# A change to a kernel

A Trainium2 kernel in raw Bass. Each change is traced through the code before it is run; then its result is given, and at the end why.

## The inputs

From the reference program:

~~~python
kernel_name = 'mk_flamingo_gated_d1_seqx_r4_7d5304'
~~~

The reference program's inputs, by name, type and shape:

~~~text
x: float32 [16, 128, 256]
ctx_1024: float32 [16, 128, 256]
g_xattn: float32 [1]
g_ffn: float32 [1]
L0_xattn_Wq: float32 [256, 256]
L0_xattn_Wk: float32 [256, 256]
L0_xattn_Wv: float32 [256, 256]
L0_xattn_Wo: float32 [256, 256]
L0_xattn_bo: float32 [256]
L0_ffn_controller: float32 [256, 32, 4]
L0_ffn_f1: float32 [256, 32, 4, 32]
L0_ffn_bias: float32 [32, 4, 32]
L0_ffn_f2: float32 [32, 4, 32, 256]
~~~

## The kernel

This version passes the check below. Parts that the changes do not touch are left out, as marked.

~~~python
from contextlib import ExitStack
import concourse.bass as bass
from concourse import mybir
F32 = mybir.dt.float32
F32R = mybir.dt.float32r
I32 = mybir.dt.int32
BF16 = mybir.dt.bfloat16
ALU = mybir.AluOpType
ACT = mybir.ActivationFunctionType
AX_X = mybir.AxisListType.X
P = 128
NB = 16
E = 256
KH = E // P
H = 16
D = E // H
HC = 4
NC = H // HC
DP = 32
VP = 3 * D
NE, NS, F = 32, 4, 32
SLOTS = NE * NS
T = 32
NG = P // T
GROUPS = NB * NG
RING = 4
XCHUNKS = ((0, 2), (2, 4), (4, 8), (8, 12), (12, 16))
EPS = 1e-5
RSQRT_SEED = float(0x5F3759DF)
NEG = -(2.0 ** 100)
def build(nc, x, ctxT, wattn, gbo, ctrl, wexp, constf, out):
    with ExitStack() as ctx:
        def sb(name, shape, dt=F32):
            return ctx.enter_context(nc.sbuf_tensor(name, shape, dt))
        def sem(name):
            return ctx.enter_context(nc.semaphore(name))
        bank = [ctx.enter_context(nc.psum_tensor(f"bank{i}", [P, 512], F32)) for i in range(8)]
# ... lines 38 to 53 left out
        ctrl_sb = sb("ctrl_sb", [P, KH, SLOTS])
        xs = sb("xs", [P, NB, E])
        stats = sb("stats", [P, NB, 6])
        mv = sb("mv", [P, NB, 2])
        ve = sb("ve", [P, NB])
        rs = sb("rs", [P, NB])
        nt = sb("nt", [P, NB])
        warm = sb("warm", [P, 1])
        xn = sb("xn", [P, 4, E])
# ... lines 63 to 85 left out
        wx = sb("wx", [P, RING, KH * P + E + 1])
        xe = sb("xe", [P, 2, KH, NS, GROUPS])
        hb = sb("hb", [P, 2, NS, GROUPS])
        yg = sb("yg", [P, 2, KH, NG, SLOTS])
        pg = sb("pg", [P, 2, P])
        ys = sb("ys", [P, 2, NG, E])
        x_loaded = [sem(f"x_loaded{i}") for i in range(len(XCHUNKS))]
        consts_loaded = sem("consts_loaded")
        maskb_ready = sem("maskb_ready")
        small_loaded = sem("small_loaded")
        gates_loaded = sem("gates_loaded")
        w_loaded = [sem(f"w_loaded{i}") for i in range(4)]
        ctx_loaded = [sem(f"ctx_loaded{i}") for i in range(2)]
        wx_loaded = [sem(f"wx_loaded{i}") for i in range(RING)]
        stored = sem("stored")
        zeroed = sem("zeroed")
        above_ready = sem("above_ready")
        w_high = sem("w_high")
        w_ready = sem("w_ready")
        dve_step = sem("dve_step")
        pool_step = sem("pool_step")
        act_warm = sem("act_warm")
        stats_ready = sem("stats_ready")
        rs_ready = sem("rs_ready")
        stats2_ready = sem("stats2_ready")
        rs2_ready = sem("rs2_ready")
        tanh_ready = sem("tanh_ready")
        bo_ready = sem("bo_ready")
        xn_ready = sem("xn_ready")
        xT_done = sem("xT_done")
        xT_ready = sem("xT_ready")
        c_high = sem("c_high")
# ... lines 118 to 159 left out
        yT_done = sem("yT_done")
        ys_ready = sem("ys_ready")
        c_done = sem("c_done")
        yo_ready = sem("yo_ready")
        BS, BT, BO, BK, BQ, BY = bank[0:2], bank[2], bank[3:5], bank[5], bank[6], bank[7]
        XQ = BQ[:, E:2 * E]
        def rstd(engine, link, lo, hi, fused=False):
            m, q, v, y, t = mv[:, lo:hi, 0], mv[:, lo:hi, 1], ve[:, lo:hi], rs[:, lo:hi], nt[:, lo:hi]
            engine.tensor_tensor(m, stats[:, lo:hi, 1], stats[:, lo:hi, 4], ALU.add)
            engine.tensor_tensor(q, stats[:, lo:hi, 1], stats[:, lo:hi, 4], ALU.subtract)
            link(engine.tensor_tensor(v, stats[:, lo:hi, 2], stats[:, lo:hi, 5], ALU.add))
            engine.tensor_scalar(m, m, 0.5, None, ALU.mult)
            engine.tensor_scalar(v, v, 1.0 / E, EPS, ALU.mult, ALU.add)
            link(engine.tensor_tensor(q, q, q, ALU.mult))
            if fused:
                link(engine.scalar_tensor_tensor(v, q, 0.25, v, ALU.mult, ALU.add))
            else:
                link(engine.tensor_scalar(q, q, 0.25, None, ALU.mult))
                link(engine.tensor_tensor(v, q, v, ALU.add))
            engine.tensor_scalar(y.bitcast(I32), v.bitcast(I32), -0.5, RSQRT_SEED, ALU.mult, ALU.add)
            link(engine.tensor_scalar(q, v, -0.5, None, ALU.mult))
            for step in range(3):
                link(engine.tensor_tensor(t, q, y, ALU.mult))
                link(engine.tensor_tensor(t, t, y, ALU.mult))
                if fused:
                    last = engine.scalar_tensor_tensor(y, t, 1.5, y, ALU.add, ALU.mult)
                else:
                    link(engine.tensor_scalar(t, t, 1.5, None, ALU.add))
                    last = engine.tensor_tensor(y, t, y, ALU.mult)
                if step < 2:
                    link(last)
            return last
        block = ctx.enter_context(nc.Block())
        @block.sync
        def _(sp):
            sp.dma_start(cT[:, 0], ctxT[0]).then_inc(ctx_loaded[0], 16)
            for i, (lo, hi) in enumerate(XCHUNKS):
                sp.dma_start(xs[:, lo:hi, :], x[lo:hi].rearrange("b s e -> s b e")).then_inc(x_loaded[i], 16)
                if i == 0:
                    sp.dma_start(cT[:, 1], ctxT[1]).then_inc(ctx_loaded[1], 16)
            sp.dma_start(ctrl_sb[:, :, :], ctrl).then_inc(small_loaded, 16)
            for r in range(RING):
                sp.dma_start(wx[:, r], wexp[r]).then_inc(wx_loaded[r], 16)
            with sp.Fori(1, NB // 2) as i:
                b = i * 2
                for k in range(2):
                    sp.wait_ge(c_ready, b + (k - 1))
                    sp.wait_ge(k_done, b + (k - 1))
                    sp.dma_start(cT[:, k], ctxT[b + k]).then_inc(ctx_loaded[k], 16)
            with sp.Fori(1, NE // RING) as i:
                e = i * RING
                for r in range(RING):
                    sp.wait_ge(e_done, e + (r - RING + 1))
                    sp.dma_start(wx[:, r], wexp[e + r]).then_inc(wx_loaded[r], 16)
            with sp.Fori(0, NB // 2) as i:
                b = i * 2
                for k in range(2):
                    sp.wait_ge(yo_ready, b + (k + 1))
                    sp.dma_start(out[b + k], xs[:, b + k, :]).then_inc(stored, 16)
            sp.wait_ge(stored, 16 * NB)
        @block.gpsimd
        def _(pool):
# ... lines 222 to 228 left out
            def split_context(k, n):
                pool.wait_ge(c_high, n)
                pool.tensor_tensor(cTl[:, k], cT[:, k], cTh[:, k].bitcast(F32), ALU.subtract).then_inc(c_ready, 1)
            def bias_x(b):
                pool.wait_ge(xn_ready, b + 1)
                pool.tensor_tensor(xs[:, b, :], xs[:, b, :], bo_sb[:, :], ALU.add).then_inc(xb_ready, 1)
            steps = [0]
            def link(ins):
                steps[0] += 1
                ins.then_inc(pool_step, 1)
                pool.wait_ge(pool_step, steps[0])
            def rstd_of_load(i):
                pool.wait_ge(stats_ready, i)
                rstd(pool, link, *XCHUNKS[i]).then_inc(rs_ready, 1)
            def rstd_of_rows(lo, hi):
                pool.wait_ge(stats2_ready, hi)
                rstd(pool, link, lo, hi).then_inc(rs2_ready, 1)
            def attend(b, k, first=False, final=False):
                for c in range(NC):
                    pool.wait_ge(p_ready, b * NC + (c + 1))
                    pool.wait_ge(rsum_ready, b * NC + (c + 1))
                    pool.tensor_tensor(pr[:, c % 2], pr[:, c % 2],
                                       rsum[:, c * HC:(c + 1) * HC, None].to_broadcast([P, HC, P]), ALU.mult)\
                        .then_inc(pn_ready, 1)
                    if c == 0 and not first and not final:
                        split_context(1 - k, b + 2)
                    if c == 1 and not final:
                        bias_x(b + 1)
            for k in range(2):
                split_context(k, k + 1)
            rstd_of_load(1)
            pool.wait_ge(bo_ready, 1)
            bias_x(0)
            attend(0, 0, first=True)
            rstd_of_load(2)
            attend(1, 1)
            rstd_of_load(3)
            attend(2, 0)
            rstd_of_load(4)
            with pool.Fori(1, NB // 2 - 1) as i:
                b = i * 2 + 1
                attend(b, 1)
                attend(b + 1, 0)
            rstd_of_rows(0, NB - 4)
            attend(NB - 1, 1, final=True)
            def split_rows(b, k4):
                pool.wait_ge(rh_ready, b + 1)
                pool.tensor_tensor(rl[:, k4], xn[:, k4], rh[:, k4].bitcast(F32), ALU.subtract).then_inc(rl_ready, 1)
            def keep_perm(b, k):
                pool.wait_ge(perm_ready, b + 1)
                pool.tensor_copy(permT[:, b, :], pc[:, k, :]).then_inc(permT_kept, 1)
            rstd_of_rows(NB - 4, NB)
            for b in range(2):
                split_rows(b, b)
            with pool.Fori(0, NB // 4 - 1) as i:
                b = i * 4
                for k4 in range(4):
                    split_rows(b + (k4 + 2), (k4 + 2) % 4)
# ... lines 287 to 292 left out
            for k in range(2):
                pool.tensor_copy(pg[:, k, :], permT[:, k, :]).then_inc(pg_ready, 1)
            with pool.Fori(1, NB // 2) as i:
                b = i * 2
                for k in range(2):
# ... lines 298 to 300 left out
        def _(pe):
            def transpose_x(b, k):
                for h in range(KH):
                    last = pe.transpose(XQ[:, h * P:(h + 1) * P], xn[:, k, h * P:(h + 1) * P], ident)
                last.then_inc(xT_done, 1)
            def project(dst, weight, src, done):
                for o in range(KH):
                    for i in range(KH):
                        last = pe.matmul(dst[:, o * P:(o + 1) * P], weight[:, i, o * P:(o + 1) * P],
                                         src[:, i, :], start=(i == 0), stop=(i == KH - 1))
                last.then_inc(done, 1)
            def project_rows(dst, high, low, m, done):
                parts = [(src[:, i, :], wt[:, m, i, :])
                         for i in range(KH) for src, wt in ((high, wh), (low, wh), (high, wl))]
                for q, (stationary, moving) in enumerate(parts):
                    last = pe.matmul(dst[:, 0:E], stationary, moving, start=(q == 0), stop=(q == len(parts) - 1))
                last.then_inc(done, 1)
            def scores(k, c):
                bs = BS[c % 2][:, :].rearrange("p (h t) -> p h t", h=HC)
                for j in range(P // DP):
                    r = slice(j * DP, (j + 1) * DP)
                    pe.matmul(bs[r, :, r], identb[:, r], causal, start=True, stop=False,
                              tile_position=(0, j * DP), skip_group_check=True)
                for j in range(P // DP):
                    r = slice(j * DP, (j + 1) * DP)
                    last = pe.matmul(bs[r, :, 0:(j + 1) * DP], qz[:, k, c // 2, c % 2, r],
                                     kd[:, k, c // 2, :, 0:(j + 1) * DP], start=False, stop=True,
                                     tile_position=(0, j * DP), skip_group_check=True)
                last.then_inc(s_done, 1)
            def transpose_p(c):
                for j in range(HC):
                    last = pe.transpose(BT[:, j * P:(j + 1) * P], pr[:, c % 2, j, :], ident)
                last.then_inc(pT_done, 1)
            def weigh_v(k, c):
                odd = c % 2
                o = (c // 2) * P
                for j in range(HC):
                    last = pe.matmul(BO[k][j * DP:(j + 1) * DP, o:o + P], va[:, k, c * HC + j, D * (1 - odd):][:, 0:DP],
                                     pT[:, c % 2, j * P:(j + 1) * P], start=(odd == 0), stop=(odd == 1),
                                     tile_position=(0, j * DP), skip_group_check=True)
                last.then_inc(av_done, 1)
            def attend(b, k, first=False, second=False, third=False, final=False):
                for c in range(NC):
                    n = b * NC + c
                    if c == 0:
                        pe.wait_ge(q_ready, b + 1)
                        pe.wait_ge(k_ready, b + 1)
                    if not first or c >= 2:
                        pe.wait_ge(p_ready, n - 1)
                    scores(k, c)
                    if not first or c == 3:
                        if c == 0 or c == 3:
                            pe.wait_ge(pT_ready_dve, 2 * b + (0 if c == 0 else 1))
                        else:
                            pe.wait_ge(pT_ready_act, 2 * b + (c - 2))
                        if c == 3:
                            pe.wait_ge(v_ready, b + 1)
                            if not first and not second:
                                pe.wait_ge(onTl_ready, b - 1)
                        weigh_v(k if c == 3 else 1 - k, (c - 3) % NC)
                    if not first or c >= 2:
                        pe.wait_ge(pn_ready, n - 1)
                        transpose_p((c - 2) % NC)
                    if c == 0 and not final:
                        pe.wait_ge(c_high, b + 2)
                        pe.wait_ge(v_ready, b + 1)
                        project(BK, wk, cT[:, 1 - k], k_done)
                    if c == 1 and not first and not second:
                        pe.wait_ge(onTl_ready, b - 1)
                        if not third:
                            pe.wait_ge(x1_ready, b - 2)
                        project_rows(BY, onTh, onTl, WO, y_done)
                    if c == 1 and not final:
                        pe.wait_ge(xn_ready, b + 2)
                        transpose_x(b, 0)
                    if c == 2 and not final:
                        pe.wait_ge(xT_ready, b + 2)
                        project(BQ, wq, xT, q_done)
                    if c == 3:
                        if not final:
                            pe.wait_ge(k_ready, b + 2)
                            pe.wait_ge(c_ready, b + 2)
                            project_rows(BK, cTh[:, 1 - k], cTl[:, 1 - k], WV, v_done)
# ... lines 384 to 423 left out
            BR, BL, BP = bank[0], bank[1], bank[2]
            BD = ((bank[3], bank[4]), (bank[5], bank[6]))
            def transpose_r(k4):
                for h in range(KH):
                    last = pe.transpose(BR[:, h * P:(h + 1) * P], xn[:, k4, h * P:(h + 1) * P], ident)
                last.then_inc(rT_done, 1)
            def logits():
                for h in range(KH):
                    last = pe.matmul(BL[:, 0:P], ctrl_sb[:, h, :], rT[:, h, :], start=(h == 0), stop=(h == KH - 1))
                last.then_inc(lg_done, 1)
            def route(b, k4, first=False, early=False, left=NB):
                k = k4 % 2
                pe.wait_ge(perm_ready, b + 1)
                if not first:
                    pe.wait_ge(pm_ready, b)
                pe.transpose(BP[:, 0:P], pc[:, k, :], ident).then_inc(pm_done, 1)
                if left > 1:
                    pe.wait_ge(rT_ready, b + 2)
                    pe.wait_ge(lt_ready, b + 1)
                    logits()
                if left > 2:
                    pe.wait_ge(rn_ready, b + 3)
                    transpose_r((k4 + 2) % 4)
                pe.wait_ge(pm_ready, b + 1)
                pe.wait_ge(rl_ready, b + 1)
                if not early:
                    pe.wait_ge(d_kept, b - 1)
                for h in range(KH):
                    for q, part in enumerate((rh, rl)):
                        last = pe.matmul(BD[k][h][:, :], part[:, k4, h * P:(h + 1) * P],
                                         permb[:, :, :].rearrange("p g s -> p (g s)"), start=(q == 0), stop=(q == 1))
                last.then_inc(d_done, 1)
# ... lines 456 to 470 left out
            BH, BE = bank[0:2], bank[2:4]
            def expert_in(k4):
                k = k4 % 2
                for s in range(NS):
                    for h in range(KH):
                        last = pe.matmul(BH[k][s * F:(s + 1) * F, 0:GROUPS],
                                         wx[:, k4, h * P + s * F:h * P + (s + 1) * F], xe[:, k, h, s, :],
                                         start=(h == 0), stop=(h == KH - 1), tile_position=(0, s * F))
                last.then_inc(h_done, 1)
            def expert_out(k4):
                k = k4 % 2
                for h in range(KH):
                    last = pe.matmul(BE[k][:, h * E:(h + 1) * E], wx[:, k4, KH * P + h * P:KH * P + (h + 1) * P],
                                     hb[:, k].rearrange("p s g -> p (s g)"), start=True, stop=True)
                last.then_inc(e_done, 1)
            def expert(e, k4, loads, first=False, final=False):
                if not final:
                    pe.wait_ge(wx_loaded[(k4 + 1) % 4], loads)
                    pe.wait_ge(xe_ready, e + 2)
                    if not first:
                        pe.wait_ge(h_ready, e)
                    expert_in((k4 + 1) % 4)
                pe.wait_ge(h_ready, e + 1)
                if not isinstance(e, int) or e >= 2:
                    pe.wait_ge(e_kept, e - 1)
                expert_out(k4)
# ... lines 497 to 509 left out
            def transpose_y(k):
                for g in range(NG):
                    for h in range(KH):
                        o = (g % 2) * E + h * P
                        last = pe.transpose(BY2[k][g // 2][:, o:o + P], yg[:, k, h, g, :], ident)
                last.then_inc(yT_done, 1)
            def combine(b, k, early=False, final=False):
                if not final:
                    pe.wait_ge(yg_ready, b + 2)
                    if not isinstance(b, int) or b >= 1:
                        pe.wait_ge(ys_ready, b)
                    transpose_y(1 - k)
                pe.wait_ge(ys_ready, b + 1)
                pe.wait_ge(pg_ready, b + 1)
                if not early:
                    pe.wait_ge(yo_ready, b - 1)
                for g in range(NG):
                    last = pe.matmul(BC[k][g * T:(g + 1) * T, 0:E], pg[:, k, g * T:(g + 1) * T],
                                     ys[:, k, g, :], start=True, stop=True, tile_position=(0, g * T))
                last.then_inc(c_done, 1)
            pe.wait_ge(e_kept, NE)
            pe.wait_ge(yg_ready, 1)
            transpose_y(0)
            combine(0, 0, early=True)
            combine(1, 1, early=True)
            with pe.Fori(1, (NB - 2) // 2) as i:
                b = i * 2
                for k in range(2):
                    combine(b + k, k)
            combine(NB - 2, 0)
            combine(NB - 1, 1, final=True)
        @block.scalar
        def _(act):
# ... lines 543 to 550 left out
            def keep_x():
                act.activation(xT[:, :, :], XQ.rearrange("p (h t) -> p h t", h=KH), ACT.Copy)\
                    .then_inc(xT_ready, 1)
            def keep_q(k):
                for r in range(2):
                    last = act.activation(qz[64 * r:64 * r + 64, k, :, r, :],
                                          BQ[64 * r:64 * r + 64, 0:E].rearrange("p (h t) -> p h t", h=KH),
                                          ACT.Copy, scale=float(D) ** -0.5)
                last.then_inc(q_ready, 1)
            def keep_v(k):
                act.activation(va[:, k, :, D:2 * D], BK[:, 0:E].rearrange("p (h d) -> p h d", h=H), ACT.Copy)\
                    .then_inc(v_ready, 1)
            def keep_pT(c):
                act.activation(pT[:, c % 2, :], BT[:, :], ACT.Copy).then_inc(pT_ready_act, 1)
            def keep_onT(k):
                act.activation(onTh[:, :, :], BO[k][:, 0:E].rearrange("p (h t) -> p h t", h=KH), ACT.Copy)\
                    .then_inc(onTh_ready, 1)
            def context_high(k):
                act.activation(cTh[:, k], cT[:, k], ACT.Copy).then_inc(c_high, 1)
            def softmax(b, k, loads=None, first=False, second=False, final=False):
                for c in range(NC):
                    n = b * NC + c
                    if not first or c >= 2:
                        act.wait_ge(pT_done, n - 1)
                    if c < 2 and not first:
                        keep_pT(c)
                    act.wait_ge(max_ready, n + 1)
                    for j in range(HC):
                        last = act.activation(pr[:, c % 2, j, :], BS[c % 2][:, j * P:(j + 1) * P], ACT.Exp,
                                              bias=nmax[:, c * HC + j:c * HC + j + 1],
                                              accum_out=psum[:, c * HC + j:c * HC + j + 1])
                    last.then_inc(p_ready, 1)
                    if c == 1 and not final:
                        act.wait_ge(xT_done, b + 2)
                        keep_x()
                    if c == 2 and not final:
                        act.wait_ge(q_done, b + 2)
                        keep_q(1 - k)
                    if c == 3:
                        if not first:
                            act.wait_ge(av_done, b * NC)
                            if not second:
                                act.wait_ge(y_done, b - 1)
                            keep_onT(1 - k)
                        if not final:
                            act.wait_ge(v_done, b + 2)
                            keep_v(1 - k)
                        if loads is not None:
                            act.wait_ge(ctx_loaded[k], loads)
                            context_high(k)
            for k in range(2):
                act.wait_ge(ctx_loaded[k], 16)
                context_high(k)
            act.wait_ge(gates_loaded, 16)
            act.activation(tg[:, :], gates_sb[:, :], ACT.Tanh).then_inc(tanh_ready, 1)
            act.wait_ge(xT_done, 1)
# ... lines 607 to 611 left out
            keep_v(0)
            softmax(0, 0, 32, first=True)
            softmax(1, 1, 32, second=True)
            softmax(2, 0, 48)
            with act.Fori(1, NB // 2 - 2) as i:
                b = i * 2 + 1
                for k in range(2):
                    softmax(b + k, 1 - k, i * 16 + (32 + 16 * k))
            softmax(NB - 3, 1, 16 * (NB // 2))
            softmax(NB - 2, 0)
            softmax(NB - 1, 1, final=True)
            act.wait_ge(pT_done, NB * NC - 1)
            keep_pT(0)
# ... lines 625 to 629 left out
            def keep_r():
                act.activation(rT[:, :, :], bank[0][:, 0:E].rearrange("p (h t) -> p h t", h=KH), ACT.Copy)\
                    .then_inc(rT_ready, 1)
            def keep_d(b, k):
                act.wait_ge(d_done, b + 1)
                for h in range(KH):
                    last = act.activation(routed[:, h, bass.ds(b * NG, NG), :],
                                          bank[3 + 2 * k + h][:, :].rearrange("p (g s) -> p g s", g=NG), ACT.Copy)
                last.then_inc(d_kept, 1)
            def rows_high(b, k4):
                act.wait_ge(rn_ready, b + 1)
                act.activation(rh[:, k4], xn[:, k4], ACT.Copy).then_inc(rh_ready, 1)
            def route(b, k4, left=NB):
                if left > 2:
                    rows_high(b + 2, (k4 + 2) % 4)
                    act.wait_ge(rT_done, b + 3)
                    keep_r()
                keep_d(b, k4 % 2)
            for b in range(2):
                rows_high(b, b)
                act.wait_ge(rT_done, b + 1)
                keep_r()
            with act.Fori(0, NB // 4 - 1) as i:
                b = i * 4
                for k4 in range(4):
                    route(b + k4, k4)
            for k4 in range(4):
                route(NB - 4 + k4, k4, left=4 - k4)
            with act.Fori(0, NE // 2) as i:
                e = i * 2
                for k in range(2):
                    act.wait_ge(e_done, e + (k + 1))
                    act.activation(routed[:, :, :, bass.ds((e + k) * NS, NS)],
                                   bank[2 + k][:, :].rearrange("p (h s g) -> p h g s", h=KH, s=NS), ACT.Copy)\
                        .then_inc(e_kept, 1)
            with act.Fori(0, NB // 2) as i:
                b = i * 2
                for k in range(2):
                    act.wait_ge(yT_done, b + (k + 1))
                    for q in range(2):
                        last = act.activation(ys[:, k, 2 * q:2 * q + 2, :],
                                              bank[4 + 2 * k + q][:, :].rearrange("p (g e) -> p g e", g=2), ACT.Copy)
                    last.then_inc(ys_ready, 1)
        @block.vector
        def _(dve):
            steps = [0]
            def link(ins):
                steps[0] += 1
                ins.then_inc(dve_step, 1)
                dve.wait_ge(dve_step, steps[0])
            def statistics(i):
                dve.wait_ge(x_loaded[i], 16)
                for b in range(*XCHUNKS[i]):
                    last = dve.bn_stats(stats[:, b, :], xs[:, b, :])
                last.then_inc(stats_ready, 1)
            dve.memset(warm[:, :], 0.0).then_inc(act_warm, 1)
            for c in range(2):
                dve.memset(BS[c][:, :], NEG).then_inc(above_ready, 1)
            dve.wait_ge(x_loaded[0], 16)
            for b in range(*XCHUNKS[0]):
                last = dve.bn_stats(stats[:, b, :], xs[:, b, :])
            link(last)
            link(rstd(dve, link, *XCHUNKS[0], fused=True))
            def split_weight(m):
                dve.wait_ge(w_loaded[2 + m], 16)
                dve.tensor_copy(wh[:, m], w[:, 2 + m]).then_inc(w_high, 1)
                dve.wait_ge(w_high, m + 1)
                dve.tensor_tensor(wl[:, m], w[:, 2 + m], wh[:, m].bitcast(F32), ALU.subtract).then_inc(w_ready, 1)
            def normalize(b, k, ready):
                dve.tensor_scalar(xn[:, k, :], xs[:, b, :], mv[:, b, 0:1], rs[:, bass.ds(b, 1)],
                                  ALU.subtract, ALU.mult).then_inc(ready, 1)
            def keep_k(k, h):
                return dve.tensor_tensor(kd[:, k, h], BK[:, None, h * P:(h + 1) * P].to_broadcast([P, HC, P]),
                                         headmask[:, :, None].to_broadcast([P, HC, P]), ALU.mult)
            def inverse_sums(n, c):
                dve.wait_ge(p_ready, n + 1)
                dve.reciprocal(rsum[:, c * HC:(c + 1) * HC], psum[:, c * HC:(c + 1) * HC]).then_inc(rsum_ready, 1)
            def low_part(b, k):
                dve.wait_ge(onTh_ready, b + 1)
                dve.tensor_tensor(onTl[:, :, :], BO[k][:, 0:E].rearrange("p (h t) -> p h t", h=KH),
                                  onTh[:, :, :].bitcast(F32), ALU.subtract).then_inc(onTl_ready, 1)
            def residual(b):
                dve.scalar_tensor_tensor(xs[:, b, :], BY[:, 0:E], tg[:, 0:1], xs[:, b, :], ALU.mult, ALU.add)\
                    .then_inc(x1_ready, 1)
            def keep_pT(c):
                dve.tensor_copy(pT[:, c % 2, :], BT[:, :]).then_inc(pT_ready_dve, 1)
            def attend(b, k, first=False, second=False, last_but_one=False, final=False):
                late = not first and not second
                for c in range(NC):
                    n = b * NC + c
                    dve.wait_ge(s_done, n + 1)
                    dve.tensor_reduce(nmax[:, c * HC:(c + 1) * HC], BS[c % 2][:, :].rearrange("p (j t) -> p j t", j=HC),
                                      AX_X, ALU.max, negate=True).then_inc(max_ready, 1)
                    if not first or c >= 1:
                        inverse_sums(n - 1, (c - 1) % NC)
                    if c == 0 and late:
                        low_part(b - 2, k)
                    if c >= 2:
                        dve.wait_ge(pT_done, n - 1)
                        keep_pT(c)
                    if c == 0 and not final:
                        dve.wait_ge(k_done, b + 2)
                        keep_k(1 - k, 0)
                    if c == 1 and not final:
                        keep_k(1 - k, 1).then_inc(k_ready, 1)
                    if c == 2 and late:
                        dve.wait_ge(y_done, b - 1)
                        dve.wait_ge(xb_ready, b - 1)
                        residual(b - 2)
                        dve.wait_ge(x1_ready, b - 1)
                        dve.bn_stats(stats[:, b - 2, :], xs[:, b - 2, :]).then_inc(stats2_ready, 1)
                    if c == 3 and not final and not last_but_one:
                        dve.wait_ge(xT_done, b + 2)
                        if isinstance(b, int):
                            dve.wait_ge(rs_ready, 1 if b < 2 else 2)
                        normalize(b + 2, 0, xn_ready)
            normalize(0, 0, xn_ready)
            dve.wait_ge(consts_loaded, 16)
            dve.wait_ge(k_done, 1)
            keep_k(0, 0)
            keep_k(0, 1).then_inc(k_ready, 1)
            split_weight(0)
            dve.wait_ge(xT_done, 1)
            normalize(1, 0, xn_ready)
            dve.wait_ge(gates_loaded, 16)
            dve.wait_ge(tanh_ready, 1)
            dve.tensor_scalar(bo_sb[:, :], bo_sb[:, :], tg[:, 0:1], None, ALU.mult).then_inc(bo_ready, 1)
            split_weight(1)
            statistics(1)
            attend(0, 0, first=True)
            statistics(2)
            attend(1, 1, second=True)
            statistics(3)
            attend(2, 0)
            statistics(4)
            attend(3, 1)
            dve.wait_ge(rs_ready, len(XCHUNKS) - 1)
            with dve.Fori(2, (NB - 2) // 2) as i:
                b = i * 2
                for k in range(2):
                    attend(b + k, k)
            attend(NB - 2, 0, last_but_one=True)
            attend(NB - 1, 1, final=True)
            inverse_sums(NB * NC - 1, NC - 1)
            low_part(NB - 2, 0)
            def finish_attention(b):
                dve.wait_ge(y_done, b + 1)
                dve.wait_ge(xb_ready, b + 1)
                residual(b)
                dve.wait_ge(x1_ready, b + 1)
                dve.bn_stats(stats[:, b, :], xs[:, b, :]).then_inc(stats2_ready, 1)
            finish_attention(NB - 2)
            dve.wait_ge(rs2_ready, 1)
            normalize(0, 0, rn_ready)
            low_part(NB - 1, 1)
            for b in range(1, 3):
                normalize(b, b, rn_ready)
            finish_attention(NB - 1)
            lg = lt[:, :].rearrange("p (g t) -> p g t", g=NG)
            def add_ramp(b):
                dve.wait_ge(lg_done, b + 1)
                dve.tensor_tensor(lt[:, :], bank[1][:, 0:P], tie, ALU.add).then_inc(lt_ready, 1)
            def pick(b, k, early):
                dve.wait_ge(lt_ready, b + 1)
                dve.tensor_reduce(gmax[:, :], lg, AX_X, ALU.max).then_inc(gmax_ready, 1)
                dve.wait_ge(gmax_ready, b + 1)
                if not early:
                    dve.wait_ge(permT_kept, b - 1)
                dve.tensor_tensor(pc[:, k, :].rearrange("p (g t) -> p g t", g=NG), lg,
                                  gmax[:, :, None].to_broadcast([P, NG, T]), ALU.is_equal).then_inc(perm_ready, 1)
            def spread(b):
                dve.wait_ge(pm_done, b + 1)
                dve.tensor_tensor(permb[:, :, :], bank[2][:, None, 0:P].to_broadcast([P, NG, P]),
                                  groupmask[:, :, None].to_broadcast([P, NG, P]), ALU.mult).then_inc(pm_ready, 1)
            def route(b, k4, early=False, left=NB):
                spread(b)
                if left > 1:
                    add_ramp(b + 1)
                if left > 3:
                    normalize(b + 3, (k4 + 3) % 4, rn_ready)
                if left > 1:
                    pick(b + 1, (k4 + 1) % 2, early)
            add_ramp(0)
            pick(0, 0, True)
            for b in range(4):
                route(b, b, early=(b == 0))
            dve.wait_ge(rs2_ready, 2)
            with dve.Fori(1, (NB - 4) // 4) as i:
                b = i * 4
                for k4 in range(4):
                    route(b + k4, k4)
            for k4 in range(4):
                route(NB - 4 + k4, k4, left=4 - k4)
            def stage(e, k):
                dve.tensor_copy(xe[:, k].rearrange("p h s g -> p h g s"),
                                routed[:, :, :, bass.ds(e * NS, NS)]).then_inc(xe_ready, 1)
            def hidden(e, k4, loads=None, early=False, left=NE):
                k = k4 % 2
                if not early:
                    dve.wait_ge(e_done, e - 1)
                dve.wait_ge(wx_loaded[k4], loads)
                dve.wait_ge(h_done, e + 1)
                for s in range(NS):
                    r = slice(s * F, (s + 1) * F)
                    last = dve.tensor_scalar(hb[r, k, s, :], bank[k][r, 0:GROUPS], wx[r, k4, KH * P + E:],
                                             0.0, ALU.add, ALU.max)
                last.then_inc(h_ready, 1)
                if left > 2:
                    stage(e + 2, k)
            dve.wait_ge(d_kept, NB)
            stage(0, 0)
            stage(1, 1)
            dve.wait_ge(zeroed, 3)
            for e in range(4):
                hidden(e, e, 16, early=(e < 2))
            with dve.Fori(1, NE // 4 - 1) as i:
                e = i * 4
                for k4 in range(4):
                    hidden(e + k4, k4, i * 16 + 16)
            for k4 in range(4):
                hidden(NE - 4 + k4, k4, 16 * (NE // 4), left=4 - k4)
            def stage_y(b, k):
                dve.tensor_copy(yg[:, k], routed[:, :, bass.ds(b * NG, NG), :]).then_inc(yg_ready, 1)
            def finish(b, k):
                dve.wait_ge(c_done, b + 1)
                dve.scalar_tensor_tensor(xs[:, b, :], bank[k][:, 0:E], tg[:, 1:2], xs[:, b, :], ALU.mult, ALU.add)\
                    .then_inc(yo_ready, 1)
            dve.wait_ge(e_kept, NE)
            stage_y(0, 0)
            stage_y(1, 1)
            for k in range(2):
                dve.wait_ge(yT_done, k + 1)
                stage_y(k + 2, k)
                finish(k, k)
            with dve.Fori(1, (NB - 2) // 2) as i:
                b = i * 2
                for k in range(2):
# ... lines 867 to 871 left out
def constants():
    import numpy as np
    rows = np.arange(P)
    ident = np.eye(P, dtype=np.float32)
    heads = ((rows[:, None] // D) % HC == np.arange(HC)[None, :]).astype(np.float32)
    step = np.arange(T, dtype=np.float32) * (np.float32(1e-6) / np.float32(T - 1))
    ramp = np.broadcast_to(np.tile(step, NG)[None, :], (P, P))
    groups = (rows[:, None] // T == np.arange(NG)[None, :]).astype(np.float32)
    mask = np.where(np.arange(DP)[None, :] <= rows[:, None] % DP, 0.0, NEG).astype(np.float32)
    return np.concatenate([ident, heads, ramp, groups, mask], axis=1)
def kernel(**inputs):
    import numpy as _np
    import concourse.bacc as _bacc
    from concourse import mybir as _mybir
    from concourse.bass_utils import run_bass_kernel_spmd as _run
    a = {name: _np.asarray(v) for name, v in inputs.items()}
    def halves(m):
        return m.reshape(KH, P, -1).transpose(1, 0, 2)
    wo = a["L0_xattn_Wo"].T.reshape(KH, NC // KH, HC, D, E).transpose(0, 2, 1, 3, 4).reshape(E, E)
    f1 = a["L0_ffn_f1"].reshape(KH, P, NE, NS * F).transpose(2, 1, 0, 3).reshape(NE, P, KH * NS * F)
# ... lines 892 to 903 left out
    for name, v in laid.items():
        v = _np.ascontiguousarray(v)
        arrays[f"in_{name}_dram"] = v
        args.append(nc.dram_tensor(f"in_{name}_dram", v.shape, _mybir.dt.from_np(v.dtype), kind="ExternalInput").ap())
    args.append(nc.dram_tensor("out_0_dram", (NB, P, E), F32, kind="ExternalOutput").ap())
# ... lines 909 to 912 left out
~~~

## The check

Each version is built for the chip and then run in the instruction-level simulator with its race detector on. The run must end, and the outputs must be finite and agree with the reference within bounds. A version can fail by a data race, a semaphore race, a deadlock, NaN or inf, wrong values, a read of memory that it has not written, or a refusal by the build. The simulator fills memory that was never written with NaN and refuses most reads of bytes that still belong to an earlier tile.

## Change 1, to the kernel above

~~~diff
--- before.py
+++ after.py
@@ -24,7 +24,8 @@
 NG = P // T
 GROUPS = NB * NG
 RING = 4
-XCHUNKS = ((0, 2), (2, 4), (4, 8), (8, 12), (12, 16))
+XCHUNKS = ((0, 4), (4, 8), (8, 12), (12, 16))
+RSTD_STAGES = 13
 EPS = 1e-5
 RSQRT_SEED = float(0x5F3759DF)
 NEG = -(2.0 ** 100)
@@ -103,12 +104,8 @@
         w_high = sem("w_high")
         w_ready = sem("w_ready")
         dve_step = sem("dve_step")
-        pool_step = sem("pool_step")
         act_warm = sem("act_warm")
         stats_ready = sem("stats_ready")
-        rs_ready = sem("rs_ready")
-        stats2_ready = sem("stats2_ready")
-        rs2_ready = sem("rs2_ready")
         tanh_ready = sem("tanh_ready")
         bo_ready = sem("bo_ready")
         xn_ready = sem("xn_ready")
@@ -163,32 +160,6 @@
         yo_ready = sem("yo_ready")
         BS, BT, BO, BK, BQ, BY = bank[0:2], bank[2], bank[3:5], bank[5], bank[6], bank[7]
         XQ = BQ[:, E:2 * E]
-        def rstd(engine, link, lo, hi, fused=False):
-            m, q, v, y, t = mv[:, lo:hi, 0], mv[:, lo:hi, 1], ve[:, lo:hi], rs[:, lo:hi], nt[:, lo:hi]
-            engine.tensor_tensor(m, stats[:, lo:hi, 1], stats[:, lo:hi, 4], ALU.add)
-            engine.tensor_tensor(q, stats[:, lo:hi, 1], stats[:, lo:hi, 4], ALU.subtract)
-            link(engine.tensor_tensor(v, stats[:, lo:hi, 2], stats[:, lo:hi, 5], ALU.add))
-            engine.tensor_scalar(m, m, 0.5, None, ALU.mult)
-            engine.tensor_scalar(v, v, 1.0 / E, EPS, ALU.mult, ALU.add)
-            link(engine.tensor_tensor(q, q, q, ALU.mult))
-            if fused:
-                link(engine.scalar_tensor_tensor(v, q, 0.25, v, ALU.mult, ALU.add))
-            else:
-                link(engine.tensor_scalar(q, q, 0.25, None, ALU.mult))
-                link(engine.tensor_tensor(v, q, v, ALU.add))
-            engine.tensor_scalar(y.bitcast(I32), v.bitcast(I32), -0.5, RSQRT_SEED, ALU.mult, ALU.add)
-            link(engine.tensor_scalar(q, v, -0.5, None, ALU.mult))
-            for step in range(3):
-                link(engine.tensor_tensor(t, q, y, ALU.mult))
-                link(engine.tensor_tensor(t, t, y, ALU.mult))
-                if fused:
-                    last = engine.scalar_tensor_tensor(y, t, 1.5, y, ALU.add, ALU.mult)
-                else:
-                    link(engine.tensor_scalar(t, t, 1.5, None, ALU.add))
-                    last = engine.tensor_tensor(y, t, y, ALU.mult)
-                if step < 2:
-                    link(last)
-            return last
         block = ctx.enter_context(nc.Block())
         @block.sync
         def _(sp):
@@ -232,17 +203,6 @@
             def bias_x(b):
                 pool.wait_ge(xn_ready, b + 1)
                 pool.tensor_tensor(xs[:, b, :], xs[:, b, :], bo_sb[:, :], ALU.add).then_inc(xb_ready, 1)
-            steps = [0]
-            def link(ins):
-                steps[0] += 1
-                ins.then_inc(pool_step, 1)
-                pool.wait_ge(pool_step, steps[0])
-            def rstd_of_load(i):
-                pool.wait_ge(stats_ready, i)
-                rstd(pool, link, *XCHUNKS[i]).then_inc(rs_ready, 1)
-            def rstd_of_rows(lo, hi):
-                pool.wait_ge(stats2_ready, hi)
-                rstd(pool, link, lo, hi).then_inc(rs2_ready, 1)
             def attend(b, k, first=False, final=False):
                 for c in range(NC):
                     pool.wait_ge(p_ready, b * NC + (c + 1))
@@ -256,20 +216,13 @@
                         bias_x(b + 1)
             for k in range(2):
                 split_context(k, k + 1)
-            rstd_of_load(1)
             pool.wait_ge(bo_ready, 1)
             bias_x(0)
             attend(0, 0, first=True)
-            rstd_of_load(2)
-            attend(1, 1)
-            rstd_of_load(3)
-            attend(2, 0)
-            rstd_of_load(4)
-            with pool.Fori(1, NB // 2 - 1) as i:
+            with pool.Fori(0, NB // 2 - 1) as i:
                 b = i * 2 + 1
                 attend(b, 1)
                 attend(b + 1, 0)
-            rstd_of_rows(0, NB - 4)
             attend(NB - 1, 1, final=True)
             def split_rows(b, k4):
                 pool.wait_ge(rh_ready, b + 1)
@@ -277,7 +230,6 @@
             def keep_perm(b, k):
                 pool.wait_ge(perm_ready, b + 1)
                 pool.tensor_copy(permT[:, b, :], pc[:, k, :]).then_inc(permT_kept, 1)
-            rstd_of_rows(NB - 4, NB)
             for b in range(2):
                 split_rows(b, b)
             with pool.Fori(0, NB // 4 - 1) as i:
@@ -580,6 +532,9 @@
                                               bias=nmax[:, c * HC + j:c * HC + j + 1],
                                               accum_out=psum[:, c * HC + j:c * HC + j + 1])
                     last.then_inc(p_ready, 1)
+                    if c == 0 and loads is not None:
+                        act.wait_ge(ctx_loaded[k], loads)
+                        context_high(k)
                     if c == 1 and not final:
                         act.wait_ge(xT_done, b + 2)
                         keep_x()
@@ -595,9 +550,6 @@
                         if not final:
                             act.wait_ge(v_done, b + 2)
                             keep_v(1 - k)
-                        if loads is not None:
-                            act.wait_ge(ctx_loaded[k], loads)
-                            context_high(k)
             for k in range(2):
                 act.wait_ge(ctx_loaded[k], 16)
                 context_high(k)
@@ -673,23 +625,47 @@
         @block.vector
         def _(dve):
             steps = [0]
-            def link(ins):
+            def step(ins):
                 steps[0] += 1
                 ins.then_inc(dve_step, 1)
+            def rstd(stage, lo, hi):
+                m, q, v, y, t = mv[:, lo:hi, 0], mv[:, lo:hi, 1], ve[:, lo:hi], rs[:, lo:hi], nt[:, lo:hi]
+                if stage > 0:
+                    dve.wait_ge(dve_step, steps[0])
+                if stage == 0:
+                    dve.tensor_tensor(m, stats[:, lo:hi, 1], stats[:, lo:hi, 4], ALU.add)
+                    dve.tensor_tensor(q, stats[:, lo:hi, 1], stats[:, lo:hi, 4], ALU.subtract)
+                    step(dve.tensor_tensor(v, stats[:, lo:hi, 2], stats[:, lo:hi, 5], ALU.add))
+                elif stage == 1:
+                    dve.tensor_scalar(m, m, 0.5, None, ALU.mult)
+                    dve.tensor_scalar(v, v, 1.0 / E, EPS, ALU.mult, ALU.add)
+                    step(dve.tensor_tensor(q, q, q, ALU.mult))
+                elif stage == 2:
+                    step(dve.scalar_tensor_tensor(v, q, 0.25, v, ALU.mult, ALU.add))
+                elif stage == 3:
+                    dve.tensor_scalar(y.bitcast(I32), v.bitcast(I32), -0.5, RSQRT_SEED, ALU.mult, ALU.add)
+                    step(dve.tensor_scalar(q, v, -0.5, None, ALU.mult))
+                elif stage % 3 == 1:
+                    step(dve.tensor_tensor(t, q, y, ALU.mult))
+                elif stage % 3 == 2:
+                    step(dve.tensor_tensor(t, t, y, ALU.mult))
+                else:
+                    step(dve.scalar_tensor_tensor(y, t, 1.5, y, ALU.add, ALU.mult))
+            def rstd_ready():
                 dve.wait_ge(dve_step, steps[0])
-            def statistics(i):
-                dve.wait_ge(x_loaded[i], 16)
-                for b in range(*XCHUNKS[i]):
+            def statistics(lo, hi):
+                dve.wait_ge(x_loaded[lo // 4], 16)
+                for b in range(lo, hi):
                     last = dve.bn_stats(stats[:, b, :], xs[:, b, :])
-                last.then_inc(stats_ready, 1)
+                step(last)
             dve.memset(warm[:, :], 0.0).then_inc(act_warm, 1)
             for c in range(2):
                 dve.memset(BS[c][:, :], NEG).then_inc(above_ready, 1)
-            dve.wait_ge(x_loaded[0], 16)
-            for b in range(*XCHUNKS[0]):
-                last = dve.bn_stats(stats[:, b, :], xs[:, b, :])
-            link(last)
-            link(rstd(dve, link, *XCHUNKS[0], fused=True))
+            statistics(0, 4)
+            rstd_ready()
+            for stage in range(RSTD_STAGES):
+                rstd(stage, 0, 4)
+            rstd_ready()
             def split_weight(m):
                 dve.wait_ge(w_loaded[2 + m], 16)
                 dve.tensor_copy(wh[:, m], w[:, 2 + m]).then_inc(w_high, 1)
@@ -713,15 +689,19 @@
                     .then_inc(x1_ready, 1)
             def keep_pT(c):
                 dve.tensor_copy(pT[:, c % 2, :], BT[:, :]).then_inc(pT_ready_dve, 1)
-            def attend(b, k, first=False, second=False, last_but_one=False, final=False):
+            def attend(b, k, first=False, second=False, last_but_one=False, final=False, rows=None):
                 late = not first and not second
                 for c in range(NC):
                     n = b * NC + c
                     dve.wait_ge(s_done, n + 1)
                     dve.tensor_reduce(nmax[:, c * HC:(c + 1) * HC], BS[c % 2][:, :].rearrange("p (j t) -> p j t", j=HC),
                                       AX_X, ALU.max, negate=True).then_inc(max_ready, 1)
+                    if rows is not None:
+                        rstd(3 * c, *rows)
                     if not first or c >= 1:
                         inverse_sums(n - 1, (c - 1) % NC)
+                    if rows is not None:
+                        rstd(3 * c + 1, *rows)
                     if c == 0 and late:
                         low_part(b - 2, k)
                     if c >= 2:
@@ -732,16 +712,20 @@
                         keep_k(1 - k, 0)
                     if c == 1 and not final:
                         keep_k(1 - k, 1).then_inc(k_ready, 1)
+                    if rows is not None:
+                        rstd(3 * c + 2, *rows)
+                    if first:
+                        statistics(4 + 3 * c, 4 + 3 * (c + 1))
                     if c == 2 and late:
                         dve.wait_ge(y_done, b - 1)
                         dve.wait_ge(xb_ready, b - 1)
                         residual(b - 2)
                         dve.wait_ge(x1_ready, b - 1)
-                        dve.bn_stats(stats[:, b - 2, :], xs[:, b - 2, :]).then_inc(stats2_ready, 1)
+                        dve.bn_stats(stats[:, b - 2, :], xs[:, b - 2, :]).then_inc(stats_ready, 1)
+                    if c == 3 and rows is not None:
+                        rstd(RSTD_STAGES - 1, *rows)
                     if c == 3 and not final and not last_but_one:
                         dve.wait_ge(xT_done, b + 2)
-                        if isinstance(b, int):
-                            dve.wait_ge(rs_ready, 1 if b < 2 else 2)
                         normalize(b + 2, 0, xn_ready)
             normalize(0, 0, xn_ready)
             dve.wait_ge(consts_loaded, 16)
@@ -755,21 +739,19 @@
             dve.wait_ge(tanh_ready, 1)
             dve.tensor_scalar(bo_sb[:, :], bo_sb[:, :], tg[:, 0:1], None, ALU.mult).then_inc(bo_ready, 1)
             split_weight(1)
-            statistics(1)
             attend(0, 0, first=True)
-            statistics(2)
-            attend(1, 1, second=True)
-            statistics(3)
+            rstd_ready()
+            attend(1, 1, second=True, rows=(4, NB))
+            rstd_ready()
             attend(2, 0)
-            statistics(4)
             attend(3, 1)
-            dve.wait_ge(rs_ready, len(XCHUNKS) - 1)
             with dve.Fori(2, (NB - 2) // 2) as i:
                 b = i * 2
                 for k in range(2):
                     attend(b + k, k)
             attend(NB - 2, 0, last_but_one=True)
-            attend(NB - 1, 1, final=True)
+            dve.wait_ge(stats_ready, NB - 3)
+            attend(NB - 1, 1, final=True, rows=(0, NB - 3))
             inverse_sums(NB * NC - 1, NC - 1)
             low_part(NB - 2, 0)
             def finish_attention(b):
@@ -777,9 +759,9 @@
                 dve.wait_ge(xb_ready, b + 1)
                 residual(b)
                 dve.wait_ge(x1_ready, b + 1)
-                dve.bn_stats(stats[:, b, :], xs[:, b, :]).then_inc(stats2_ready, 1)
+                dve.bn_stats(stats[:, b, :], xs[:, b, :]).then_inc(stats_ready, 1)
             finish_attention(NB - 2)
-            dve.wait_ge(rs2_ready, 1)
+            rstd_ready()
             normalize(0, 0, rn_ready)
             low_part(NB - 1, 1)
             for b in range(1, 3):
@@ -801,19 +783,24 @@
                 dve.wait_ge(pm_done, b + 1)
                 dve.tensor_tensor(permb[:, :, :], bank[2][:, None, 0:P].to_broadcast([P, NG, P]),
                                   groupmask[:, :, None].to_broadcast([P, NG, P]), ALU.mult).then_inc(pm_ready, 1)
-            def route(b, k4, early=False, left=NB):
+            def route(b, k4, early=False, left=NB, stages=()):
                 spread(b)
+                for stage in stages[:2]:
+                    rstd(stage, NB - 3, NB)
                 if left > 1:
                     add_ramp(b + 1)
                 if left > 3:
                     normalize(b + 3, (k4 + 3) % 4, rn_ready)
+                for stage in stages[2:]:
+                    rstd(stage, NB - 3, NB)
                 if left > 1:
                     pick(b + 1, (k4 + 1) % 2, early)
             add_ramp(0)
             pick(0, 0, True)
+            dve.wait_ge(stats_ready, NB)
             for b in range(4):
-                route(b, b, early=(b == 0))
-            dve.wait_ge(rs2_ready, 2)
+                route(b, b, early=(b == 0), stages=range(4 * b, min(4 * b + 4, RSTD_STAGES)))
+            rstd_ready()
             with dve.Fori(1, (NB - 4) // 4) as i:
                 b = i * 4
                 for k4 in range(4):
~~~

### Trace

1. The hunks in order.
 - Constants: `XCHUNKS` becomes four chunks of four batches, and `RSTD_STAGES = 13` is new.
 - Semaphores `pool_step`, `rs_ready`, `stats2_ready` and `rs2_ready` go. `x_loaded` shrinks from 5 to 4.
 - The shared `rstd` goes (`mv`, `ve`, `rs`, `nt`, `stats`).
 - Pool: `link`, `rstd_of_load` and `rstd_of_rows` go, and its loop becomes `Fori(0, NB // 2 - 1)`.
 - ACT: `context_high(k)` moves from `c == 3` to `c == 0` (`cT`, `cTh`, `c_high`, `ctx_loaded`).
 - DVE: `step`, staged `rstd`, `rstd_ready` and `statistics(lo, hi)` appear, with `dve_step`.
 - DVE `attend`: gains `rows`; with `first` it runs `statistics(4 + 3 * c, 4 + 3 * (c + 1))`; `stats_ready` now counts second-norm statistics.
 - DVE main sequence: new `rstd_ready` and `stats_ready` waits.
 - DVE `route`: gains `stages` over rows 13 to 15.

2. Loads. SP issues four `dma_start(xs[:, lo:hi, :], ...)`, each with its own semaphore: `x_loaded[0]` batches 0–3, `[1]` 4–7, `[2]` 8–11, `[3]` 12–15. The `i == 0` branch still loads `cT[:, 1]`. Each semaphore receives one +16, so each wait of 16 means that its own chunk has landed.

3. Pool loop. `b = i * 2 + 1` for i = 0..6 gives attend 1,2, then 7,8 in the middle, and 13,14 at the end; `attend(0)` precedes and `attend(15, final=True)` follows. All 16 batches appear once. The removed Pool waits on `stats_ready` and `stats2_ready` protected only the removed arithmetic, which is now on DVE. Bias remains gated by `xn_ready, b + 1`.

4. Moved `context_high`. Can `cTh[:, k]` be overwritten while still read? At softmax(b), slot k holds context b. Its V projection is PE attend(b-1), `c == 3`, and for b ≥ 1 ACT met `wait_ge(v_done, (b-1) + 2)` before `keep_v` in the preceding softmax. Pool's subtraction for context b raises `c_ready` to b+1, which SP waits for before loading context b+2, and ACT waits for that load. For b = 0 the wait before `keep_v(0)` lies in left-out lines, so that one ordering is not established from print.

5. Can the earlier wait deadlock? In softmax(0), `ctx_loaded[0] >= 32` needs `c_ready >= 1` and `k_done >= 1`, both from the prologue. In softmax(3), slot 1 and `loads = 48` mean context 5, which needs `c_ready >= 4` and `k_done >= 4`, from attend(2) `c == 0`. In softmax(13), 16 * 8 = 128 covers context 15, the eighth load of slot 1. None depends on later ACT work, so no cycle forms.

6. Staged `rstd`. Stage 0 forms sums; 1 forms the mean, scaled `v` and `q*q`; 2 adds; 3 seeds `y` and sets `q`; 4–6, 7–9 and 10–12 are three Newton rounds (4 % 3 = 1, 5 % 3 = 2, 6 % 3 = 0). Each stage above 0 begins with `wait_ge(dve_step, steps[0])`, so every operand comes from a step already waited for. The Trainium skill's Vector engine page says that the drain does not make a same-engine read-after-write safe; these waits supply that. In stages 0, 1 and 3 only the last instruction increments, and the queue is FIFO. All calls are in unrolled Python, not in a `Fori`, so the static counter holds.

7. First `rstd`. `statistics(0, 4)` waits for `x_loaded[0]`, covering exactly batches 0–3; `rstd_ready()`, thirteen stages and another `rstd_ready()` follow. `normalize` of 0, 1, 2 and 3 (the last in attend(1)) uses only these rows.

8. The new `statistics` calls in attend(0), run by hand with `dve.wait_ge(x_loaded[lo // 4], 16)`:
 - c = 0: (4, 7), waits `x_loaded[1]`; batches 4, 5, 6 are in chunk 1.
 - c = 1: (7, 10), waits `x_loaded[1]` again; batches 7, 8, 9, of which 8 and 9 are in chunk 2.
 - c = 2: (10, 13), waits `x_loaded[2]`; batch 12 is in chunk 3.
 - c = 3: (13, 16), waits `x_loaded[3]`; covered.
 The groups of three do not coincide with the chunks of four.

9. Does anything else order chunk 2 before `bn_stats(stats[:, 8, :], xs[:, 8, :])`? Before that read DVE has met `x_loaded[0]`, `x_loaded[1]`, `consts_loaded`, `gates_loaded`, `w_loaded[2]` and `[3]`, `k_done` up to 2, `s_done` up to 2, `p_ready` 1, and the earlier `xT_done` and `tanh_ready`. No printed line on PE, Pool or ACT waits for `x_loaded[2]`. The increment of `p_ready` to 1 comes before ACT's `ctx_loaded[0] >= 32` wait, so even that later SP load does not reach DVE by c = 1.

10. Could DMA order stand in? Chunk 1 is issued before chunk 2, so its completion says nothing of chunk 2. The Trainium skill's DMA page states that completion is not FIFO per issuing engine and that only the full 16 means that all data landed. The DMA write of `xs[:, 8:12, :]` and the DVE reads of batches 8 and 9 are therefore unordered. At c = 2, `p_ready >= 2` does follow ACT's wait for context 2, issued after chunk 3.

11. Remaining places. Attend(1) runs `rows=(4, NB)` after `rstd_ready()`, and a second `rstd_ready()` precedes normalize(4) in attend(2). The `bn_stats` after `residual` of 0..12 raises `stats_ready` to 13 = `NB - 3` by the end of attend(14), matching the wait. Rows 0–12 are finished in attend(15) and awaited before `normalize(0, 0, rn_ready)`. The two `finish_attention` calls and attend(15) make 16, matching `wait_ge(stats_ready, NB)`. Routes 0–3 take stages 0–3, 4–7, 8–11 and 12, while normalizing rows 3–6 only; `rstd_ready()` precedes rows 13–15.

12. Weighing. The fault lies at c = 1 of attend(0): two batches are read with no wait for their chunk. The loads were issued far earlier and may well have landed, so the values may be right; the missing edge exists on every schedule. The forecast is a data race on `xs`, reported by the race detector, with a read of unlanded NaN as the less likely first sign.

Verdict before the run: it fails with a data race (chance of passing: 4 in 100).

### Result

The version failed with a data race.

~~~text
RaceCondition: Single-core race (core 0)
READ(xs) without proper synchronization with prior op WRITE(xs) that updates x_loaded2 to 16, but this READ only waited on x_loaded2 >= 0. The prior op is SDMA packets on HWDGE queue of SP (qSPDynamicHW) engines 0,1,2,3,4,5,6,7,8,9,10,11,12,13,14,15 (#4 on engine 0).
Prior Instruction I-56 :  SP DMACopy out=[dt.float32@xs_set+2048:[[4096, 128], [256, 4], [1, 256]]] in=[dt.float32@in_x_dram_set+262144:[[256, 128], [32768, 4], [1, 256]]] queue=qSPDynamicHW mode=Copy oob_is_err=True cce_op=AluOpType.bypass single_packet=False ant_dge_precooked=True  update:S[x_loaded2]+=16
Current Instruction I-2280 : DVE BNStats out=[dt.float32@stats_set+48:[[96, 128], [1, 6]]] in=[dt.float32@xs_set+2048:[[4096, 128], [1, 256]]] 
~~~

## Trying a fix

Step 8 found it: the read of `xs_set+2048` is batch 8, its output `stats_set+48` is `stats[:, 8, :]`, and the write at +2048 with four batches is chunk 2, counted by `x_loaded2`. `statistics(7, 10)` waits only for `x_loaded[1]`; `statistics(10, 13)` likewise misses `x_loaded[3]`.

~~~diff
--- before.py
+++ after.py
@@ -655,5 +655,5 @@
                 dve.wait_ge(dve_step, steps[0])
             def statistics(lo, hi):
-                dve.wait_ge(x_loaded[lo // 4], 16)
+                dve.wait_ge(x_loaded[(hi - 1) // 4], 16)
                 for b in range(lo, hi):
                     last = dve.bn_stats(stats[:, b, :], xs[:, b, :])
~~~

The calls now wait for chunks 0, 1, 2, 3 and 3. Batch 7 rests on chunk 1, waited for at c = 0; batches 10 and 11 rest on chunk 2, waited for at c = 1. No load of `xs` waits for compute, so no deadlock arises. The remaining risk is a second fault behind this one, in the moved `context_high` or the staged `rstd`; the printed counts match, so passing is likely. Chance of passing: 90 in 100.

The patched version passed the check.

The patched version passed, so the check found no second fault behind the race; it was not run on a chip. The patch cures the fault in the crossing group `statistics(7, 10)`. It orders slightly more than needed: batch 7 now waits for chunk 2, and batches 10 and 11 for chunk 3. Batches 7, 10 and 11 keep their own chunk's wait only through the preceding call. Nothing of the change is undone.

## Why change 1 failed

The deciding rule is from the Trainium skill's DMA page: only the full 16 means that all of a load's data landed. The wait for chunk 1 says nothing of chunk 2, issued after it. The starting kernel was safe because its `statistics(i)` waited on `x_loaded[i]` and read only `XCHUNKS[i]`. A chip could compute statistics from unlanded bytes; not run.

The trace in hindsight. The forecast was right. Steps 8 to 10 decided it, and for batches 8 and 9 they hold. The message confirms batch 8 as the first unordered read. It does not show batch 12; the patched version waits there as well. Step 4 left one ordering for b = 0 to left-out lines; the patched version keeps the moved `context_high` and passes the check, so the checker finds no fault there. The trace named no second, separate fault.

To carry over. When a loop that consumes DMA-loaded data is regrouped, compare each group's full range with the load chunks: a wait chosen from the first index does not cover a group that crosses into the next chunk's semaphore.
